# A change to a kernel

A Trainium2 kernel in raw Bass. Each change is traced through the code before it is run; then its result is given, and at the end why.

## The inputs

From the reference program:

~~~python
kernel_name = 'mk_flamingo_gated_d1_seqx_r8_34ac9a'
~~~

The reference program's inputs, by name, type and shape:

~~~text
x: float32 [16, 128, 256]
ctx_2048: float32 [16, 128, 256]
g_xattn: float32 [1]
g_ffn: float32 [1]
L0_xattn_ssm_kernel: float32 [16, 256]
L0_xattn_D: float32 [16]
L0_ffn_w_norm: float32 [256]
L0_ffn_w_router: float32 [256, 32]
L0_ffn_w_gate: float32 [32, 256, 176]
L0_ffn_w_up: float32 [32, 256, 176]
L0_ffn_w_down: float32 [32, 176, 256]
L0_ffn_sw_gate: float32 [256, 704]
L0_ffn_sw_up: float32 [256, 704]
L0_ffn_sw_down: float32 [704, 256]
L0_ffn_w_shared_gate: float32 [256, 1]
~~~

## The kernel

This version passes the check below. Parts that the changes do not touch are left out, as marked.

~~~python
from contextlib import ExitStack
import concourse.bass as bass
from concourse import mybir
F32 = mybir.dt.float32
F32R = mybir.dt.float32r
BF16 = mybir.dt.bfloat16
U32 = mybir.dt.uint32
ALU = mybir.AluOpType
ACT = mybir.ActivationFunctionType
AX = mybir.AxisListType
P = 128
B, S, L = 16, 128, 256
HD = 8
H = S // HD
G, GB = 4, 4
NP_ = H // 2
E, K, F = 32, 4, 176
FC = F // 2
CAP = 128
FS = 704
NF = FS // P
FR = FS - NF * P
NJ = NF + 1
ROW = L + E + 1
NR = E + 1
U = 8
ACCR = B * S + CAP
KPAD = 384
KVR = 8
HPARTS = 4
TILES_AT = [[4, 5], [6], [7, 8], [9], [10, 11], [12], [13, 14], [15]]
FAR = 1.0e6
LN_EPS, RMS_EPS = 1e-5, 1e-6
def flamingo_block(nc, x, ctx_in, g_xattn, g_ffn, ssm_kernel, ssm_D, w_norm, w_router, w_gate, w_up,
                   w_down, sw_gate, sw_up, sw_down, w_shared_gate, out):
    scratch_k = nc.dram_tensor("kernel_padded", [H, KPAD], F32).ap()
    buf = nc.dram_tensor("dispatched", [E * CAP, ROW], F32).ap()
    accs = [nc.dram_tensor(f"expert_sum{i}", [ACCR, L], F32).ap() for i in range(2)]
    with ExitStack() as stack:
        def sb(name, shape, dt=F32):
            return stack.enter_context(nc.sbuf_tensor(name, shape, dt))
        def ps(name, shape):
            return stack.enter_context(nc.psum_tensor(name, shape, F32))
        def sem(name):
            return stack.enter_context(nc.semaphore(name))
        x_sb = sb("x_sb", [P, B, L])
        KT, QT, TTN, KVN = 4096, 4096, H * L, KVR * 2 * GB * 2 * 48
        WGU, WD = 2 * 2 * F, 2 * L
        e_sizes = [U * WGU, U * WD, U * ROW, 2 * 2 * CAP, 2 * F, 2 * F, 2 * 2 * CAP, U * L]
        arena = sb("arena", [P, max(KT + QT + TTN + KVN, sum(e_sizes))])
        kT = arena[:, 0:KT].rearrange("m (g p e i) -> m g p e i", g=G, p=NP_, i=HD)
        qT = arena[:, KT:KT + QT].rearrange("l (g p e i) -> l g p e i", g=G, p=NP_, i=HD)
        TT = arena[:, KT + QT:KT + QT + TTN].rearrange("m (h l) -> m h l", h=H)
        o_kv = KT + QT + TTN
        kv = arena[:, o_kv:o_kv + KVN].rearrange("m (p e n) -> m p e n", p=KVR, n=48)
        e_parts, at = [], 0
        for n in e_sizes:
            e_parts.append(arena[:, at:at + n])
            at += n
        wgu = e_parts[0].rearrange("p (e c f) -> p e c f", e=U, c=2)
        wd = e_parts[1].rearrange("p (e c f) -> p e c f", e=U, c=2)
        xe = e_parts[2].rearrange("p (e r) -> p e r", e=U)
        xeT = e_parts[3].rearrange("p (e c n) -> p e c n", e=2, c=2)
        sge = e_parts[4].rearrange("p (e f) -> p e f", e=2)
        ae = e_parts[5].rearrange("p (e f) -> p e f", e=2)
        aeT = e_parts[6][0:FC].rearrange("p (e c n) -> p e c n", e=2, c=2)
        ye = e_parts[7].rearrange("p (e l) -> p e l", e=U)
        ctx_st = sb("ctx_st", [P, GB, L])
        q_st = sb("q_st", [P, GB, L])
        Z = sb("Z", [P, 2, 16, HD, HD])
        oT = sb("oT", [P, 2 * GB, S])
        LO, HI = 0, 1
        def split(name, shape, more=0):
            with nc.sbuf_tensor(name + "_raw", [P, shape[0] * shape[1] + more], F32) as raw:
                pass
            low = sb(name + "_low", [P] + shape, F32R)
            high = sb(name + "_high", [P] + shape, F32R)
            return raw, (low, high)
        xnT = [sb("xnT_" + n, [P, 2, GB * S], F32R) for n in ("low", "high")]
        raw, act = split("act", [NJ, GB * S], H * L - NJ * GB * S)
        act_raw = raw[:, 0:NJ * GB * S].rearrange("p (j n) -> p j n", j=NJ)
        hankel = raw[:, 0:H * L].rearrange("m (h l) -> m h l", l=L)
        rows = sb("rows", [P, GB, ROW])
        silu_s = ctx_st[:, 0:2].rearrange("p a l -> p (a l)")
        lgT = ctx_st[:, 2:4].rearrange("p a l -> p (a l)")
        raw, swgu = split("swgu", [2, 2 * FS])
        swgu_raw = raw[:].rearrange("p (c f) -> p c f", c=2)
        raw, swd = split("swd", [NJ, L])
        swd_raw = raw[:].rearrange("p (j l) -> p j l", j=NJ)
        raw, wr = split("wr", [2, P])
        wr_raw = raw[:].rearrange("p (c e) -> p c e", c=2)
        wsg = sb("wsg", [P, 2])
        wn = sb("wn", [P, 2])
        lg = sb("lg", [P, GB, NR])
        ident = sb("ident", [P, P])
# ... lines 96 to 125 left out
        M = sb("M", [P, GB, E], BF16)
# ... lines 127 to 131 left out
        dsu = sb("dsu", [P, GB * K], U32)
        ide = sb("ide", [P, U], U32)
        def f32(ap):
            return ap.bitcast(F32)
        Y = ps("Y", [P, 4, 512])
        pg = ps("pg", [P, 512])
        pu = ps("pu", [P, 512])
        pd = ps("pd", [P, 2, L])
        pm = ps("pm", [P, 512])
        tbank = [pg[:], pu[:], pd[:].rearrange("p a l -> p (a l)"), pm[:]]
        Y0 = Y[:, 0:2, :].rearrange("p a (b l) -> p (a b) l", l=L)
        Y1 = Y[:, 2:4, :]
        names = """send_open wait_held ker_in gate_in wr_in wr_ready wn_in sw_in swd_in w_high w_low kpad_out buf_init acc_init
            out_done consts ident_ready kp_zero kp_ready z_ready tanh_done stats_ready rq_ready powed q_ready tr1_done
            k_evac q_evac flip_done tt_ready kv_ready conv_done y_used o_ready oT_done x1_ready base_coef
            base_ready xn_ready xn_tr xnT_high xnT_ready lgT_done lgT_ready lg_done topk_ready exp_done rows_ready m_ready
            rank_done dst_ready dispatched gate_done up_done silu_done act_ready act_high act_low down_done down_used dve_step pool_step
            e_tr e_xT e_gu e_silu e_act e_atr e_aT e_y e_yout fin_add fin_load""".split()
        s = {n: sem(n) for n in names}
        x_sem = [sem(f"x_in{g}") for g in range(G)]
        ctx_sem = [sem(f"ctx_in{i}") for i in range(GB)]
        hankel_sem = [sem(f"hankel_in{i}") for i in range(HPARTS)]
        disp_sem = s["dispatched"]
        w_sem = [sem(f"w_in{i}") for i in range(U)]
        xe_sem = [sem(f"xe_in{i}") for i in range(U)]
        add_sem = [sem(f"added{i}") for i in range(2)]
        facc = [sem(f"acc_in{i}") for i in range(4)]
        CREDIT = 2
        def done(e):
            return e + (CREDIT + 1)
        def free(e):
            return e + (CREDIT - 1)
        def s_done(n):
            return n + 2
        def s_free(n):
            return n + 1
        def added(k):
            return 16 * k + 16
        block = stack.enter_context(nc.Block())
        @block.sync
        def _(sp):
            sp.wait_ge(s["kp_zero"], 1)
            sp.dma_start(kp[:, P - 1:P - 1 + L], ssm_kernel).then_inc(s["ker_in"], 16)
            sp.dma_start(d_sb[:], ssm_D.rearrange("(h o) -> h o", o=1)).then_inc(s["ker_in"], 16)
            def load_x(g):
                sp.dma_start(x_sb[:, GB * g:GB * g + GB, :],
                             x[GB * g:GB * g + GB].rearrange("b s l -> s b l")).then_inc(x_sem[g], 16)
            load_x(0)
            for b in range(GB):
                sp.dma_start(ctx_st[:, b, :], ctx_in[b]).then_inc(ctx_sem[b], 16)
            sp.wait_ge(s["kp_ready"], 1)
# ... lines 183 to 185 left out
            for i in range(HPARTS):
                h0, hn = i * H // HPARTS, H // HPARTS
                sp.dma_start(hankel[:, h0:h0 + hn, :],
                             bass.AP(scratch_k.tensor, scratch_k.offset + h0 * KPAD, [[1, P], [KPAD, hn], [1, L]])
                             ).then_inc(hankel_sem[i], 16)
            load_x(2)
# ... lines 192 to 209 left out
            sp.dma_start(buf.rearrange("(e p) r -> p e r", p=P), zrow[:].rearrange("p (o r) -> p o r", o=1).broadcast_to([P, E, ROW])).then_inc(s["buf_init"], 16)
            for a in accs:
                sp.dma_start(a.rearrange("(n p) l -> p n l", p=P),
                             zrow[:, 0:L].rearrange("p (o r) -> p o r", o=1).broadcast_to([P, ACCR // P, L])).then_inc(s["acc_init"], 16)
            def weights(e, slot):
                sp.dma_start(wgu[:, slot, :, 0:F], w_gate[bass.ds(e, 1)].rearrange("o (p c) f -> p (o c) f", c=2)).then_inc(w_sem[slot], 16)
                sp.dma_start(wgu[:, slot, :, F:2 * F], w_up[bass.ds(e, 1)].rearrange("o (p c) f -> p (o c) f", c=2)).then_inc(w_sem[slot], 16)
                sp.dma_start(wd[0:FC, slot, :, :], w_down[bass.ds(e, 1)].rearrange("o (p c) f -> p (o c) f", c=2)).then_inc(w_sem[slot], 16)
            sp.wait_ge(s["conv_done"], NP_ * G)
            sp.wait_ge(s["o_ready"], NP_ * G)
            for e in range(U):
                weights(e, e)
            sp.wait_ge(disp_sem, 16 * GB * K * G)
            for e in range(U):
                sp.dma_start(xe[:, e, :], buf[e * CAP:(e + 1) * CAP, :]).then_inc(xe_sem[e], 16)
            with sp.Fori(1, E // U) as i:
                for u in range(U):
                    sp.wait_ge(s["e_y"], done(U * i + (u - U)))
                    weights(i * U + u, u)
                    sp.wait_ge(s["e_yout"], done(U * i + (u - U)))
                    sp.dma_start(xe[:, u, :], buf[bass.ds((i * U + u) * CAP, CAP), :]).then_inc(xe_sem[u], 16)
            sp.wait_ge(add_sem[0], added(E // 2 - 1))
            sp.wait_ge(add_sem[1], added(E // 2 - 1))
            for g in range(G):
                for i in range(2):
                    sp.dma_start(arena[:, (2 * g + i) * GB * L:(2 * g + i + 1) * GB * L].rearrange("p (b l) -> p b l", l=L),
                                 accs[i][g * GB * P:(g + 1) * GB * P, :].rearrange("(b p) l -> p b l", p=P)).then_inc(facc[g], 16)
            for g in range(G):
                sp.wait_ge(s["fin_add"], g + 1)
                sp.dma_start(out[GB * g:GB * g + GB].rearrange("b s l -> s b l"), x_sb[:, GB * g:GB * g + GB, :]).then_inc(s["out_done"], 16)
            sp.wait_ge(s["out_done"], 16 * G)
        @block.gpsimd
        def _(pool):
            step = [0]
            def link(ins):
                step[0] += 1
                ins.then_inc(s["pool_step"], 1)
                pool.wait_ge(s["pool_step"], step[0])
            link(pool.memset(kp, 0.0))
            pool.sem_inc(s["kp_zero"], 1)
            link(pool.memset(ident[:], 0.0))
            link(pool.affine_select(out=ident[:], in_=ident[:], compare_op=ALU.not_equal, fill=1.0, base=0,
                                    pattern=[[-1, P]], channel_multiplier=1))
            pool.sem_inc(s["ident_ready"], 1)
            link(pool.memset(neg_half[:], -0.5))
            link(pool.memset(wr_raw[:, :, NR:], 0.0))
            last_slot = pool.to_reg(E * CAP - 1)
            last_row = pool.to_reg(ACCR - 1)
            def rsqrt(dst_, src_, sem_, n):
                pool.tensor_tensor(dst_, src_, neg_half[:, 0:n], ALU.pow).then_inc(sem_, 1)
            pool.memset(flip[:], 0.0).then_inc(s["pool_step"], 1)
            step[0] += 1
# ... lines 262 to 264 left out
            def query_scales(g):
                pool.wait_ge(s["stats_ready"], g + 1)
                rsqrt(rq[:, GB * g:GB * g + GB], vq[:, GB * g:GB * g + GB], s["rq_ready"], GB)
# ... lines 268 to 280 left out
            def products(g, p):
                k = kT[:, bass.ds(g, 1), p].rearrange("m o e i -> m (o e) i")
                o = kv[:, p % KVR].rearrange("m e (a r t) -> m e a r t", a=3, r=4)
                for blk, (lo, hi) in enumerate(((0, 0), (0, 4), (4, 4))):
                    i0 = k[:, :, lo:lo + 4].rearrange("m e (r t) -> m e r t", t=1).broadcast_to([P, 16, 4, 4])
                    i1 = k[:, :, hi:hi + 4].rearrange("m e (t r) -> m e t r", t=1).broadcast_to([P, 16, 4, 4])
                    ins = pool.tensor_tensor(o[:, :, blk], i0, i1, ALU.mult)
                ins.then_inc(s["kv_ready"], 1)
# ... lines 289 to 294 left out
            def send(g):
                pool.wait_ge(s["dst_ready"], g + 1)
                pool.wait_ge(s["rows_ready"], g + 1)
                pool.sem_inc(s["send_open"], 1)
                for b in range(GB):
                    for k in range(K):
                        pool.indirect_dma_start(buf, bass.IndirectOffsetOnAxis(ap=dsu[:, b * K + k:b * K + k + 1], axis=0),
                                                rows[:, b, :], None, bounds_check=last_slot, oob_is_err=False
                                                ).then_inc(disp_sem, 16)
            def scales(g):
                pool.wait_ge(s["x1_ready"], g + 1)
                rsqrt(rs[:], vs[:], s["powed"], 2 * GB)
            def act_low(gs, js):
                for j in js:
                    w = min(P, FS - j * P)
                    pool.wait_ge(s["act_high"], NJ * gs + j + 1)
                    pool.tensor_tensor(act[LO][0:w, j, :], act_raw[0:w, j, :], f32(act[HI][0:w, j, :]), ALU.subtract
                                       ).then_inc(s["act_low"], 1)
            def next_products(g, first, end):
                for p in range(first, end):
                    pool.wait_ge(s["conv_done"], NP_ * g + p + 1)
                    products(g + 1, p)
            pool.wait_ge(s["k_evac"], 2 * GB)
            next_products(0, 0, NP_ // 2)
            def low(ready, low_, raw, high):
                pool.wait_ge(s["w_high"], ready)
                pool.tensor_tensor(low_, raw, f32(high), ALU.subtract).then_inc(s["w_low"], 1)
            low(1, wr[LO][:], wr_raw, wr[HI][:])
            scales(0)
# ... lines 324 to 329 left out
            next_products(0, NP_ // 2, NP_)
            with pool.Fori(1, G - 1) as g:
                send(g - 1)
                next_products(g, 0, NP_ // 2)
                act_low(g - 1, range(2))
                scales(g)
                act_low(g - 1, range(2, NJ))
                next_products(g, NP_ // 2, NP_)
            send(G - 2)
            act_low(G - 2, range(2))
            scales(G - 1)
            act_low(G - 2, range(2, NJ))
            send(G - 1)
            pool.wait_ge(s["acc_init"], 32)
            def add(i, u, first):
                pool.wait_ge(s["e_yout"], done(U * i + u))
                if not first:
                    pool.wait_ge(add_sem[u % 2], added(U // 2 * i + (u // 2 - 1)))
                pool.sem_inc(s["send_open"], 1)
                pool.indirect_dma_start(accs[u % 2], bass.IndirectOffsetOnAxis(ap=ide[:, u:u + 1], axis=0),
                                        ye[:, u, :], None, compute_op=ALU.add, bounds_check=last_row
                                        ).then_inc(add_sem[u % 2], 16)
            for u in range(U):
                add(0, u, u < 2)
            with pool.Fori(1, E // U) as i:
                for u in range(U):
                    add(i, u, False)
        @block.scalar
        def _(act_e):
            def evac_inputs(t):
                g, b = t // GB, t % GB
                act_e.wait_ge(s["tr1_done"], t + 1)
                act_e.activation(kT[:, g].rearrange("m p (c b h) i -> m c p b (h i)", c=2, b=GB)[:, :, :, b],
                                 tbank[b][:, 0:2 * P].rearrange("m (c p r) -> m c p r", c=2, p=NP_), ACT.Copy
                                 ).then_inc(s["k_evac"], 1)
                act_e.activation(qT[:, g].rearrange("m p (h c b) i -> m c (p h) b i", c=2, b=GB)[:, :, :, b],
                                 tbank[b][:, 2 * P:4 * P].rearrange("m (c h i) -> m c h i", c=2, i=HD), ACT.Copy
                                 ).then_inc(s["q_evac"], 1)
            for t in range(GB):
# ... lines 369 to 374 left out
            act_e.activation(wr_raw[:, :, E], wsg[:], ACT.Copy).then_inc(s["wr_ready"], 1)
            def silu_chunk(gs, j):
                act_e.wait_ge(s["gate_done"], NJ * gs + j + 1)
                act_e.wait_ge(s["act_ready"], s_free(NJ * gs + j))
                if j < NF:
                    ins = act_e.activation(silu_s[:], pg[:], ACT.Silu)
                else:
                    ins = act_e.activation(silu_s[P - FR:P, :], pg[0:FR, :], ACT.Silu)
                ins.then_inc(s["silu_done"], 1)
            def act_high(gs, j):
                w = min(P, FS - j * P)
                act_e.wait_ge(s["act_ready"], s_done(NJ * gs + j))
                act_e.activation(act[HI][0:w, j, :], act_raw[0:w, j, :], ACT.Copy).then_inc(s["act_high"], 1)
            def shared_parts(gs):
                for j in range(NJ):
                    silu_chunk(gs, j)
                    act_high(gs, j)
            def xn_parts(g):
                for c in range(2):
                    act_e.wait_ge(s["xn_tr"], 2 * g + c + 1)
                    act_e.activation(xnT[HI][:, c], Y1[:, c, :], ACT.Copy,
                                     scale=wn[:, c:c + 1]).then_inc(s["xnT_high"], 1)
                act_e.wait_ge(s["lgT_done"], g + 1)
                act_e.activation(lgT[:], pm[:], ACT.Copy).then_inc(s["lgT_ready"], 1)
            def base_rows(g):
                act_e.wait_ge(s["base_coef"], g + 1)
                for b in range(GB):
                    xb = x_sb[:, bass.ds(g * GB + b, 1), :].rearrange("p o l -> p (o l)")
                    ins = act_e.activation(xb, xb, ACT.Identity, bias=bb[:, b:b + 1], scale=ba[:, b:b + 1])
                ins.then_inc(s["base_ready"], 1)
            def exps(g):
                act_e.wait_ge(s["topk_ready"], g + 1)
                for b in range(GB):
                    act_e.activation(ex[:, b, :], lg[:, b, 0:E], ACT.Exp, bias=nmx[:, b:b + 1],
                                     accum_out=esum[:, b:b + 1])
                act_e.activation(ez[:], lg[:, :, E], ACT.Exp, scale=-1.0).then_inc(s["exp_done"], 1)
# ... lines 411 to 432 left out
            shared_parts(G - 1)
            def e_xT(e, u):
                act_e.wait_ge(s["e_tr"], e + 1)
                act_e.wait_ge(s["e_gu"], free(e))
                for c in range(2):
                    ins = act_e.activation(xeT[:, u % 2, c, :], Y[:, 2 + u % 2, c * P:(c + 1) * P], ACT.Copy,
                                           scale=wn[:, c:c + 1])
                ins.then_inc(s["e_xT"], 1)
            def e_step(i, u, last=False):
                if not last:
                    e_xT(U * i + (u + 1), u + 1)
                act_e.wait_ge(s["e_gu"], done(U * i + u))
                act_e.wait_ge(s["e_act"], free(U * i + u))
                act_e.activation(sge[:, u % 2, :], Y[:, u % 2, 0:F], ACT.Silu).then_inc(s["e_silu"], 1)
            act_e.sem_inc(s["e_xT"], CREDIT)
            e_xT(0, 0)
# ... lines 449 to 454 left out
        def _(dve):
            def chain(base):
                n = [0]
                def link(ins):
                    n[0] += 1
                    ins.then_inc(s["dve_step"], 1)
                    dve.wait_ge(s["dve_step"], base + n[0])
                link.n = n
                return link
            def x_tile(g, b):
                return x_sb[:, bass.ds(g * GB + b, 1), :].rearrange("p o l -> p (o l)")
# ... lines 466 to 468 left out
            dve.wait_ge(s["ker_in"], 32)
            dve.tensor_tensor(kp[:, P - 1:P], kp[:, P - 1:P], d_sb[:], ALU.add).then_inc(s["kp_ready"], 1)
            def q_stats(g):
                dve.wait_ge(x_sem[g], 16)
                for b in range(GB * g, GB * g + GB):
                    ins = dve.bn_stats(st6[:, b, :], x_sb[:, b, :])
                link0(ins)
                for b in range(GB * g, GB * g + GB):
                    ins = dve.bn_aggr(mvq[:, b, :], st6[:, b, :])
                link0(ins)
                dve.tensor_scalar(vq[:, GB * g:GB * g + GB], mvq[:, GB * g:GB * g + GB, 1], LN_EPS, None, ALU.add
                                  ).then_inc(s["stats_ready"], 1)
            def query(t):
                dve.wait_ge(s["rq_ready"], t // GB + 1)
                if t >= GB:
                    dve.wait_ge(s["tr1_done"], t - GB + 1)
                dve.tensor_scalar(q_st[:, t % GB, :], x_sb[:, t, :], mvq[:, t, 0:1], rq[:, t:t + 1],
                                  ALU.subtract, ALU.mult).then_inc(s["q_ready"], 1)
# ... lines 487 to 511 left out
            def reduce(g, p):
                dve.wait_ge(s["y_used"], NP_ * g + p + 1)
                dve.tensor_reduce(oT[:, :, 2 * HD * p:2 * HD * (p + 1)].rearrange("l e (a j) -> l a e j", a=2),
                                  Z[:, p % 2].rearrange("l (a e) j t -> l a e j t", a=2), AX.X, ALU.add).then_inc(s["o_ready"], 1)
            def act_chunk(gs, j):
                dve.wait_ge(s["silu_done"], s_done(NJ * gs + j))
                if j < NF:
                    dve.wait_ge(s["up_done"], NF * gs + j + 1)
                    ins = dve.tensor_tensor(act_raw[:, j, :], silu_s[:], pu[:], ALU.mult)
                else:
                    ins = dve.tensor_tensor(act_raw[0:FR, j, :], silu_s[P - FR:P, :], pg[P - FR:P, :], ALU.mult)
                ins.then_inc(s["act_ready"], 1)
            def act_low(gs, j):
                w = min(P, FS - j * P)
                dve.wait_ge(s["act_high"], NJ * gs + j + 1)
                dve.tensor_tensor(act[LO][0:w, j, :], act_raw[0:w, j, :], f32(act[HI][0:w, j, :]), ALU.subtract
                                  ).then_inc(s["act_low"], 1)
            def down_evac(gs, half):
                dve.wait_ge(s["down_done"], 2 * gs + half + 1)
                dve.wait_ge(s["base_ready"], gs + 1)
                for b in range(2 * half, 2 * half + 2):
                    ins = dve.scalar_tensor_tensor(out=x_tile(gs, b), in0=pd[:, b % 2, :], scalar=sgf[:, b:b + 1],
                                                   in1=x_tile(gs, b), op0=ALU.mult, op1=ALU.add)
                ins.then_inc(s["down_used"], 1)
            NL = 23
            def tokens(g, shared, last=False):
                link = chain(n0 + NL * g)
                dve.wait_ge(s["oT_done"], g + 1)
# ... lines 540 to 542 left out
                link(ins)
                dve.sem_inc(s["wait_held"], 1)
                for b in range(GB):
                    ins = dve.bn_stats(st6[:, b, :], x_tile(g, b))
                link(ins)
                dve.sem_inc(s["wait_held"], 1)
                for b in range(GB):
                    ins = dve.bn_aggr(mv[:, b, :], st6[:, b, :])
                link(ins)
                dve.tensor_scalar(vs[:, 1], mv[:, :, 1], 1.0 + RMS_EPS, RMS_EPS * LN_EPS, ALU.mult, ALU.add)
                dve.tensor_scalar(vs[:, 0], mv[:, :, 1], LN_EPS, None, ALU.add).then_inc(s["x1_ready"], 1)
                if shared:
                    act_chunk(g - 1, 3)
# ... lines 556 to 578 left out
                link(dve.tensor_copy(lg[:], pm[:].rearrange("p (b n) -> p b n", b=GB)[:, :, 0:NR]))
                dve.sem_inc(s["wait_held"], 1)
                for b in range(GB):
                    ins = dve.max(mx[:, b, :], lg[:, b, 0:E])
# ... lines 583 to 591 left out
                with nc.allow_low_precision(reason="sums of zeros and at most one 1"):
                    dve.tensor_reduce(M[:], oh[:].rearrange("p b k e -> p b e k"), AX.X, ALU.add).then_inc(s["m_ready"], 1)
                if shared:
                    down_evac(g - 1, 0)
# ... lines 596 to 612 left out
                link(dve.tensor_reduce(dst[:], pk[:], AX.X, ALU.add))
                dve.tensor_copy(dsu[:], dst[:].rearrange("p b k -> p (b k)")).then_inc(s["dst_ready"], 1)
                if shared:
                    down_evac(g - 1, 1)
# ... lines 617 to 631 left out
            dve.wait_ge(s["tanh_done"], 1)
            tokens(0, False)
            def group(g, last):
                reduce(g, 0)
                for p in range(2, NP_):
                    mult(g, p)
                    reduce(g, p - 1)
                    if p % 2 == 0:
                        act_chunk(g - 1, p // 2 - 1)
                reduce(g, NP_ - 1)
                tokens(g, True, last)
            with dve.Fori(1, G - 1) as g:
                group(g, False)
            group(G - 1, True)
            for j in range(NJ):
                act_chunk(G - 1, j)
                act_low(G - 1, j)
            down_evac(G - 1, 0)
            down_evac(G - 1, 1)
            for n in ("e_act", "e_aT", "e_yout"):
                dve.sem_inc(s[n], CREDIT)
            def e_act(e, u):
                dve.wait_ge(s["e_silu"], e + 1)
                dve.wait_ge(s["e_atr"], free(e))
                dve.tensor_tensor(ae[:, u % 2, :], sge[:, u % 2, :], Y[:, u % 2, F:2 * F], ALU.mult).then_inc(s["e_act"], 1)
            def e_aT(e, u):
                dve.wait_ge(s["e_atr"], done(e))
                dve.wait_ge(s["e_y"], free(e))
                dve.tensor_copy(aeT[:, u % 2], (pg, pu)[u % 2][0:FC, 0:2 * CAP].rearrange("f (c n) -> f c n", c=2)
                                ).then_inc(s["e_aT"], 1)
            def e_yout(i, u, first):
                e = U * i + u
                if not first:
                    dve.wait_ge(add_sem[u % 2], added(U // 2 * i + (u // 2 - U // 2)))
                dve.wait_ge(s["e_y"], done(e))
                dve.tensor_copy(ide[:, u:u + 1], xe[:, u, ROW - 1:ROW])
                dve.tensor_scalar(ye[:, u, :], (pd[:, 0, :], pm[:, 0:L])[u % 2], xe[:, u, bass.ds(e + L, 1)], None,
                                  ALU.mult).then_inc(s["e_yout"], 1)
            def e_step(i, u, first=False, last=False):
                e = U * i + u
                if not last or u + 2 < U:
                    e_act(e + 2, u + 2)
                if not last or u + 1 < U:
                    e_aT(e + 1, u + 1)
                e_yout(i, u, first)
            e_act(0, 0)
            e_act(1, 1)
            e_aT(0, 0)
            for u in range(U):
                e_step(0, u, first=True)
            with dve.Fori(1, E // U - 1) as i:
                for u in range(U):
                    e_step(i, u)
            for u in range(U):
                e_step(E // U - 1, u, last=True)
            for g in range(G):
                dve.wait_ge(facc[g], 32)
                xs = x_sb[:, GB * g:GB * g + GB, :].rearrange("p b l -> p (b l)")
                for i in range(2):
                    a = arena[:, (2 * g + i) * GB * L:(2 * g + i + 1) * GB * L]
                    if i:
                        dve.wait_ge(s["fin_load"], g + 1)
                    dve.tensor_tensor(xs, xs, a, ALU.add).then_inc(s["fin_add" if i else "fin_load"], 1)
        @block.tensor
        def _(pe):
            pe.wait_ge(s["ident_ready"], 1)
            def input_transposes(t):
                b = t % GB
                pe.wait_ge(ctx_sem[b], 16 * (t // GB + 1))
                pe.wait_ge(s["q_ready"], t + 1)
                if t >= GB:
                    pe.wait_ge(s["q_evac"], t - GB + 1)
                for c in range(2):
                    pe.transpose(tbank[b][:, c * P:(c + 1) * P], ctx_st[:, b, c * P:(c + 1) * P], ident[:])
                for c in range(2):
                    ins = pe.transpose(tbank[b][:, (2 + c) * P:(3 + c) * P], q_st[:, b, c * P:(c + 1) * P], ident[:])
                ins.then_inc(s["tr1_done"], 1)
            for t in range(GB):
                input_transposes(t)
            for n in range(8):
# ... lines 712 to 715 left out
                pe.matmul(Y[:, n % 4, :], flip[:], hankel[:, 2 * n:2 * n + 2, :].rearrange("m h l -> m (h l)"),
                          start=True, stop=True).then_inc(s["flip_done"], 1)
            def conv(g, p, first=False):
                pe.wait_ge(s["kv_ready"], NP_ * g + p + 1)
                if p >= 2:
                    pe.wait_ge(s["y_used"], NP_ * g + p - 1)
                elif not first:
                    pe.wait_ge(s["x1_ready"], g) if p == 0 else pe.wait_ge(s["xnT_ready"], 2 * g)
                for hh in range(2):
                    h = 2 * p + hh
                    yv = Y[:, 2 * (p % 2) + hh, :].rearrange("l (c b n) -> l c b n", c=2, b=GB)[:, :, :, 0:48]
                    kvv = kv[:, p % KVR].rearrange("m (c b h) n -> m c b h n", c=2, b=GB)[:, :, :, hh]
                    pe.matmul(yv[:, 0], TT[:, h, 0:P], kvv[:, 0], start=True, stop=True)
                    pe.matmul(yv[:, 1], TT[:, h, P:L], kvv[:, 0], start=True, stop=False)
                    ins = pe.matmul(yv[:, 1], TT[:, h, 0:P], kvv[:, 1], start=False, stop=True)
                ins.then_inc(s["conv_done"], 1)
            PARTS = ((HI, HI), (HI, LO), (LO, HI))
            def split_product(out_, operands):
                n = len(PARTS) * len(operands)
                for k in range(n):
                    lhsT, rhs = operands[k // len(PARTS)]
                    a, b = PARTS[k % len(PARTS)]
                    ins = pe.matmul(out_, lhsT(a), rhs(b), start=(k == 0), stop=(k == n - 1))
                return ins
            def columns(w, c, o):
                return (lambda part: w[part][:, c, o:o + P]), (lambda part: xnT[part][:, c, :])
            def gate_up(gs, j):
                pe.wait_ge(s["silu_done"], s_free(NJ * gs + j))
                pe.wait_ge(s["xnT_ready"], 2 * gs + 2)
                if j == 0:
                    pe.wait_ge(s["act_ready"], s_free(NJ * gs))
                first = j * P if j < NF else 2 * NF * P
                split_product(pg[:], [columns(swgu, c, first) for c in range(2)]).then_inc(s["gate_done"], 1)
                if j < NF:
                    pe.wait_ge(s["act_ready"], s_free(NJ * gs + j))
                    split_product(pu[:], [columns(swgu, c, (NF + j) * P) for c in range(2)]).then_inc(s["up_done"], 1)
            def down(gs, half):
                pe.wait_ge(s["act_low"], NJ * gs + NJ)
                pe.wait_ge(s["down_used"], s_free(2 * gs + half))
                for b in range(2 * half, 2 * half + 2):
                    def chunk(j):
                        w = min(P, FS - j * P)
                        return (lambda part: act[part][0:w, j, b * S:(b + 1) * S]), (lambda part: swd[part][0:w, j, :])
                    ins = split_product(pd[:, b % 2, :], [chunk(j) for j in range(NJ)])
                ins.then_inc(s["down_done"], 1)
            def out_tr(g):
                pe.wait_ge(s["o_ready"], NP_ * g + NP_)
                for b in range(GB):
                    for c in range(2):
                        ins = pe.transpose(Y0[:, b, c * P:(c + 1) * P], oT[:, c * GB + b, :], ident[:])
                ins.then_inc(s["oT_done"], 1)
            def xn_transposes(g):
                pe.wait_ge(s["xn_ready"], g + 1)
                for c in range(2):
                    for b in range(GB):
                        ins = pe.transpose(Y1[:, c, b * S:(b + 1) * S], rows[:, b, c:L:2], ident[:])
                    ins.then_inc(s["xn_tr"], 1)
            def logits(g):
                pe.wait_ge(s["xnT_ready"], 2 * g + 2)
                ins = split_product(pm[:], [columns(wr, c, 0) for c in range(2)])
                ins.then_inc(s["lgT_done"], 1)
            def logit_transposes(g):
                pe.wait_ge(s["lgT_ready"], g + 1)
                for b in range(GB):
                    ins = pe.transpose(pm[:, b * P:(b + 1) * P], lgT[:, b * S:(b + 1) * S], ident[:])
                ins.then_inc(s["lg_done"], 1)
            def rank(g):
                pe.wait_ge(s["m_ready"], g + 1)
                for b in range(GB):
                    o = pm[:, b * E:(b + 1) * E]
                    pe.matmul(o, tri[:], M[:, b, :], start=True, stop=(b == 0))
                    for a in range(b):
                        pe.matmul(o, ones[:], M[:, a, :], start=False, stop=(a == b - 1))
                for a in range(GB):
                    ins = pe.matmul(pm[:, GB * E:(GB + 1) * E], ones[:], M[:, a, :], start=(a == 0), stop=(a == GB - 1))
                ins.then_inc(s["rank_done"], 1)
# ... lines 792 to 805 left out
            pe.wait_ge(s["w_low"], 5)
            def group(g, last):
                for p in range(2, NP_):
                    conv(g, p)
                    if p % 2 == 0:
                        gate_up(g - 1, p // 2 - 1)
                out_tr(g)
                for j in range(3, NJ):
                    gate_up(g - 1, j)
                xn_transposes(g)
                if not last:
                    conv(g + 1, 0)
                logits(g)
                if not last:
                    conv(g + 1, 1)
                logit_transposes(g)
                down(g - 1, 0)
                rank(g)
                down(g - 1, 1)
            with pe.Fori(1, G - 1) as g:
                group(g, False)
            group(G - 1, True)
            for j in range(NJ):
                gate_up(G - 1, j)
            down(G - 1, 0)
            down(G - 1, 1)
            for n in ("e_gu", "e_atr", "e_y"):
                pe.sem_inc(s[n], CREDIT)
            pe.wait_ge(s["down_used"], s_done(2 * G - 1))
            pe.wait_ge(s["dst_ready"], G)
            def x_tr(e, i, u):
                pe.wait_ge(xe_sem[u], 16 * i + 16)
                pe.wait_ge(s["e_xT"], free(e))
                for c in range(2):
                    ins = pe.transpose(Y[:, 2 + u % 2, c * P:(c + 1) * P], xe[:, u, c:L:2], ident[:])
                ins.then_inc(s["e_tr"], 1)
            def gate_up_e(e, i, u):
                pe.wait_ge(w_sem[u], 48 * i + 48)
                pe.wait_ge(s["e_xT"], done(e))
                pe.wait_ge(s["e_act"], free(e))
                for c in range(2):
                    ins = pe.matmul(Y[:, u % 2, 0:2 * F], xeT[:, u % 2, c, :], wgu[:, u, c, :], start=(c == 0), stop=(c == 1))
                ins.then_inc(s["e_gu"], 1)
            def a_tr(e, u):
                pe.wait_ge(s["e_act"], done(e))
                pe.wait_ge(s["e_aT"], free(e))
                for c in range(2):
                    ins = pe.transpose((pg, pu)[u % 2][0:FC, c * CAP:(c + 1) * CAP], ae[:, u % 2, c:F:2], ident[:])
                ins.then_inc(s["e_atr"], 1)
            def down_e(e, u):
                pe.wait_ge(s["e_aT"], done(e))
                pe.wait_ge(s["e_yout"], free(e))
                for c in range(2):
                    ins = pe.matmul((pd[:, 0, :], pm[:, 0:L])[u % 2], aeT[:, u % 2, c, :], wd[0:FC, u, c, :],
                                    start=(c == 0), stop=(c == 1))
                ins.then_inc(s["e_y"], 1)
            def at(i, u):
                return U * i + u, i + u // U, u % U
            def e_step(i, u, last):
                for ahead, part in ((3, x_tr), (2, gate_up_e)):
                    if not last or u + ahead < U:
                        part(*at(i, u + ahead))
                if not last or u + 1 < U:
                    a_tr(at(i, u + 1)[0], (u + 1) % U)
                down_e(at(i, u)[0], u)
            x_tr(*at(0, 0))
            x_tr(*at(0, 1))
            gate_up_e(*at(0, 0))
            x_tr(*at(0, 2))
            gate_up_e(*at(0, 1))
            a_tr(0, 0)
            with pe.Fori(0, E // U - 1) as i:
                for u in range(U):
                    e_step(i, u, False)
            for u in range(U):
                e_step(E // U - 1, u, True)
_INS = ['x', 'ctx_2048', 'g_xattn', 'g_ffn', 'L0_xattn_ssm_kernel', 'L0_xattn_D', 'L0_ffn_w_norm', 'L0_ffn_w_router',
        'L0_ffn_w_gate', 'L0_ffn_w_up', 'L0_ffn_w_down', 'L0_ffn_sw_gate', 'L0_ffn_sw_up', 'L0_ffn_sw_down',
        'L0_ffn_w_shared_gate']
def kernel(**inputs):
    import numpy as _np
    import concourse.bacc as _bacc
    from concourse import mybir as _mybir
    from concourse.bass_utils import run_bass_kernel_spmd as _run
    nc = _bacc.Bacc("TRN2", target_bir_lowering=False, num_devices=1)
    arrays, args = {}, []
    for name in _INS:
        a = _np.ascontiguousarray(inputs[name])
        arrays[f"in_{name}_dram"] = a
        args.append(nc.dram_tensor(f"in_{name}_dram", a.shape, _mybir.dt.from_np(a.dtype), kind="ExternalInput").ap())
    args.append(nc.dram_tensor("out_0_dram", (B, S, L), F32, kind="ExternalOutput").ap())
    flamingo_block(nc, *args)
    r = _run(nc, [arrays], core_ids=[0])
    return r.results[0]["out_0_dram"]
~~~

## The check

Each version is built for the chip and then run in the instruction-level simulator with its race detector on. The run must end, and the outputs must be finite and agree with the reference within bounds. A version can fail by a data race, a semaphore race, a deadlock, NaN or inf, wrong values, a read of memory that it has not written, or a refusal by the build. The simulator fills memory that was never written with NaN and refuses most reads of bytes that still belong to an earlier tile. The race detector takes semaphore waits and drains, with what follows from them, as order. Queue order serves between TensorE's matmuls and transposes, except in the row-tile case below; on another engine it does not order a compute instruction's write after an earlier compute instruction's read, whatever the distance. It also counts as data races, when nothing orders them, two engines on one PSUM bank and 32-partition quadrant, reads included; two matmuls from different row tiles of one tiling mode into one bank and quadrant; and two Pool instructions in which different Q7 cores both read or both write the same 16 partitions, the cores being counted from each operand's start partition. A wait on an engine's compute instruction covers its earlier compute instructions. Most reads of SBUF or PSUM bytes last written under another tensor's name are refused, padding included.

## Change 1, to the kernel above

~~~diff
--- before.py
+++ after.py
@@ -65,6 +65,7 @@
         ae = e_parts[5].rearrange("p (e f) -> p e f", e=2)
         aeT = e_parts[6][0:FC].rearrange("p (e c n) -> p e c n", e=2, c=2)
         ye = e_parts[7].rearrange("p (e l) -> p e l", e=U)
+        sum0 = arena[:, 0:B * L].rearrange("p (i b l) -> p i b l", i=2 * G, b=2)
         ctx_st = sb("ctx_st", [P, GB, L])
         q_st = sb("q_st", [P, GB, L])
         Z = sb("Z", [P, 2, 16, HD, HD])
@@ -80,6 +81,7 @@
         raw, act = split("act", [NJ, GB * S], H * L - NJ * GB * S)
         act_raw = raw[:, 0:NJ * GB * S].rearrange("p (j n) -> p j n", j=NJ)
         hankel = raw[:, 0:H * L].rearrange("m (h l) -> m h l", l=L)
+        sum1 = raw[:, 0:B * L].rearrange("p (i b l) -> p i b l", i=2 * G, b=2)
         rows = sb("rows", [P, GB, ROW])
         silu_s = ctx_st[:, 0:2].rearrange("p a l -> p (a l)")
         lgT = ctx_st[:, 2:4].rearrange("p a l -> p (a l)")
@@ -146,7 +148,7 @@
             k_evac q_evac flip_done tt_ready kv_ready conv_done y_used o_ready oT_done x1_ready base_coef
             base_ready xn_ready xn_tr xnT_high xnT_ready lgT_done lgT_ready lg_done topk_ready exp_done rows_ready m_ready
             rank_done dst_ready dispatched gate_done up_done silu_done act_ready act_high act_low down_done down_used dve_step pool_step
-            e_tr e_xT e_gu e_silu e_act e_atr e_aT e_y e_yout fin_add fin_load""".split()
+            e_tr e_xT e_gu e_silu e_act e_atr e_aT e_y e_yout fin_add sum1_added""".split()
         s = {n: sem(n) for n in names}
         x_sem = [sem(f"x_in{g}") for g in range(G)]
         ctx_sem = [sem(f"ctx_in{i}") for i in range(GB)]
@@ -155,7 +157,8 @@
         w_sem = [sem(f"w_in{i}") for i in range(U)]
         xe_sem = [sem(f"xe_in{i}") for i in range(U)]
         add_sem = [sem(f"added{i}") for i in range(2)]
-        facc = [sem(f"acc_in{i}") for i in range(4)]
+        facc0 = [sem(f"sum0_in{i}") for i in range(2 * G)]
+        facc1 = [sem(f"sum1_in{i}") for i in range(2 * G)]
         CREDIT = 2
         def done(e):
             return e + (CREDIT + 1)
@@ -165,8 +168,12 @@
             return n + 2
         def s_free(n):
             return n + 1
+        TAIL = 4
+        def sum_of(u, last):
+            return u % 2 if not last or u < U - TAIL else 0
         def added(k):
             return 16 * k + 16
+        ALL0, ALL1 = E // 2 + TAIL // 2 - 1, E // 2 - TAIL // 2 - 1
         block = stack.enter_context(nc.Block())
         @block.sync
         def _(sp):
@@ -228,16 +235,16 @@
                     weights(i * U + u, u)
                     sp.wait_ge(s["e_yout"], done(U * i + (u - U)))
                     sp.dma_start(xe[:, u, :], buf[bass.ds((i * U + u) * CAP, CAP), :]).then_inc(xe_sem[u], 16)
-            sp.wait_ge(add_sem[0], added(E // 2 - 1))
-            sp.wait_ge(add_sem[1], added(E // 2 - 1))
-            for g in range(G):
-                for i in range(2):
-                    sp.dma_start(arena[:, (2 * g + i) * GB * L:(2 * g + i + 1) * GB * L].rearrange("p (b l) -> p b l", l=L),
-                                 accs[i][g * GB * P:(g + 1) * GB * P, :].rearrange("(b p) l -> p b l", p=P)).then_inc(facc[g], 16)
-            for g in range(G):
-                sp.wait_ge(s["fin_add"], g + 1)
-                sp.dma_start(out[GB * g:GB * g + GB].rearrange("b s l -> s b l"), x_sb[:, GB * g:GB * g + GB, :]).then_inc(s["out_done"], 16)
-            sp.wait_ge(s["out_done"], 16 * G)
+            sp.wait_ge(add_sem[1], added(ALL1))
+            for i in range(2 * G):
+                sp.dma_start(sum1[:, i], accs[1][i * 2 * P:(i + 1) * 2 * P, :].rearrange("(b p) l -> p b l", p=P)).then_inc(facc1[i], 16)
+            sp.wait_ge(add_sem[0], added(ALL0))
+            for i in range(2 * G):
+                sp.dma_start(sum0[:, i], accs[0][i * 2 * P:(i + 1) * 2 * P, :].rearrange("(b p) l -> p b l", p=P)).then_inc(facc0[i], 16)
+            for i in range(2 * G):
+                sp.wait_ge(s["fin_add"], i + 1)
+                sp.dma_start(out[2 * i:2 * i + 2].rearrange("b s l -> s b l"), x_sb[:, 2 * i:2 * i + 2, :]).then_inc(s["out_done"], 16)
+            sp.wait_ge(s["out_done"], 16 * 2 * G)
         @block.gpsimd
         def _(pool):
             step = [0]
@@ -341,19 +348,25 @@
             act_low(G - 2, range(2, NJ))
             send(G - 1)
             pool.wait_ge(s["acc_init"], 32)
-            def add(i, u, first):
+            def add(i, u, first=False, last=False):
+                a = sum_of(u, last)
+                k = U // 2 * i + u // 2
+                if last and u >= U - TAIL:
+                    k = U // 2 * i + u - (U - TAIL) // 2
                 pool.wait_ge(s["e_yout"], done(U * i + u))
                 if not first:
-                    pool.wait_ge(add_sem[u % 2], added(U // 2 * i + (u // 2 - 1)))
+                    pool.wait_ge(add_sem[a], added(k - 1))
                 pool.sem_inc(s["send_open"], 1)
-                pool.indirect_dma_start(accs[u % 2], bass.IndirectOffsetOnAxis(ap=ide[:, u:u + 1], axis=0),
+                pool.indirect_dma_start(accs[a], bass.IndirectOffsetOnAxis(ap=ide[:, u:u + 1], axis=0),
                                         ye[:, u, :], None, compute_op=ALU.add, bounds_check=last_row
-                                        ).then_inc(add_sem[u % 2], 16)
+                                        ).then_inc(add_sem[a], 16)
             for u in range(U):
-                add(0, u, u < 2)
-            with pool.Fori(1, E // U) as i:
+                add(0, u, first=u < 2)
+            with pool.Fori(1, E // U - 1) as i:
                 for u in range(U):
-                    add(i, u, False)
+                    add(i, u)
+            for u in range(U):
+                add(E // U - 1, u, last=True)
         @block.scalar
         def _(act_e):
             def evac_inputs(t):
@@ -684,14 +697,16 @@
                     e_step(i, u)
             for u in range(U):
                 e_step(E // U - 1, u, last=True)
-            for g in range(G):
-                dve.wait_ge(facc[g], 32)
-                xs = x_sb[:, GB * g:GB * g + GB, :].rearrange("p b l -> p (b l)")
-                for i in range(2):
-                    a = arena[:, (2 * g + i) * GB * L:(2 * g + i + 1) * GB * L]
-                    if i:
-                        dve.wait_ge(s["fin_load"], g + 1)
-                    dve.tensor_tensor(xs, xs, a, ALU.add).then_inc(s["fin_add" if i else "fin_load"], 1)
+            def add_sum(i, part, sem_):
+                dve.wait_ge(sem_, 16)
+                xs = x_sb[:, 2 * i:2 * i + 2, :]
+                return dve.tensor_tensor(xs, xs, part[:, i], ALU.add)
+            for i in range(2 * G):
+                ins = add_sum(i, sum1, facc1[i])
+            ins.then_inc(s["sum1_added"], 1)
+            dve.wait_ge(s["sum1_added"], 1)
+            for i in range(2 * G):
+                add_sum(i, sum0, facc0[i]).then_inc(s["fin_add"], 1)
         @block.tensor
         def _(pe):
             pe.wait_ge(s["ident_ready"], 1)
@@ -733,12 +748,13 @@
             def split_product(out_, operands):
                 n = len(PARTS) * len(operands)
                 for k in range(n):
-                    lhsT, rhs = operands[k // len(PARTS)]
+                    if k % len(PARTS) == 0:
+                        lhsT, rhs = operands[k // len(PARTS)]()
                     a, b = PARTS[k % len(PARTS)]
                     ins = pe.matmul(out_, lhsT(a), rhs(b), start=(k == 0), stop=(k == n - 1))
                 return ins
             def columns(w, c, o):
-                return (lambda part: w[part][:, c, o:o + P]), (lambda part: xnT[part][:, c, :])
+                return lambda: ((lambda part: w[part][:, c, o:o + P]), (lambda part: xnT[part][:, c, :]))
             def gate_up(gs, j):
                 pe.wait_ge(s["silu_done"], s_free(NJ * gs + j))
                 pe.wait_ge(s["xnT_ready"], 2 * gs + 2)
@@ -750,13 +766,15 @@
                     pe.wait_ge(s["act_ready"], s_free(NJ * gs + j))
                     split_product(pu[:], [columns(swgu, c, (NF + j) * P) for c in range(2)]).then_inc(s["up_done"], 1)
             def down(gs, half):
-                pe.wait_ge(s["act_low"], NJ * gs + NJ)
+                pe.wait_ge(s["act_low"], NJ * gs + NJ - 1)
                 pe.wait_ge(s["down_used"], s_free(2 * gs + half))
                 for b in range(2 * half, 2 * half + 2):
                     def chunk(j):
+                        if b == 2 * half and j == NJ - 1:
+                            pe.wait_ge(s["act_low"], NJ * gs + NJ)
                         w = min(P, FS - j * P)
                         return (lambda part: act[part][0:w, j, b * S:(b + 1) * S]), (lambda part: swd[part][0:w, j, :])
-                    ins = split_product(pd[:, b % 2, :], [chunk(j) for j in range(NJ)])
+                    ins = split_product(pd[:, b % 2, :], [lambda j=j: chunk(j) for j in range(NJ)])
                 ins.then_inc(s["down_done"], 1)
             def out_tr(g):
                 pe.wait_ge(s["o_ready"], NP_ * g + NP_)
@@ -828,11 +846,8 @@
             for j in range(NJ):
                 gate_up(G - 1, j)
             down(G - 1, 0)
-            down(G - 1, 1)
             for n in ("e_gu", "e_atr", "e_y"):
                 pe.sem_inc(s[n], CREDIT)
-            pe.wait_ge(s["down_used"], s_done(2 * G - 1))
-            pe.wait_ge(s["dst_ready"], G)
             def x_tr(e, i, u):
                 pe.wait_ge(xe_sem[u], 16 * i + 16)
                 pe.wait_ge(s["e_xT"], free(e))
@@ -871,8 +886,10 @@
             x_tr(*at(0, 0))
             x_tr(*at(0, 1))
             gate_up_e(*at(0, 0))
+            down(G - 1, 1)
             x_tr(*at(0, 2))
             gate_up_e(*at(0, 1))
+            pe.wait_ge(s["down_used"], s_done(2 * G - 1))
             a_tr(0, 0)
             with pe.Fori(0, E // U - 1) as i:
                 for u in range(U):
~~~

### Trace

1. Hunks in the diff's order.
 - `sum0 = arena[:, 0:B * L]`: columns 0..4095 viewed as 8 parts of [2, 256].
 - `sum1 = raw[:, 0:B * L]`: the same view over the act raw tensor.
 - Semaphores: `fin_load` becomes `sum1_added`; four `facc` become `facc0` and `facc1`, eight each.
 - `TAIL`, `sum_of`, `ALL0`, `ALL1`: new counts for `add_sem`.
 - SP tail: waits on `add_sem[1]`, loads sum1, waits on `add_sem[0]`, loads sum0, writes eight output parts.
 - Pool `add`: the last four experts go to `accs[0]`, and the last trip is peeled.
 - DVE tail: two passes over `x_sb` with `sum1_added` between them.
 - PE `split_product`/`columns`: operands become callables.
 - PE `down`: first waits for `act_low` at NJ-1, with the full wait before the last chunk.
 - PE tail: `down(G - 1, 1)` moves behind `gate_up_e(*at(0, 0))`, the `down_used` wait moves before `a_tr`, and the `dst_ready` wait is removed.

2. Sizes. NJ = 6, so the raw act tensor has 6*512 + (16*256 - 3072) = 4096 columns, and B*L = 4096 fits exactly. The arena's wgu part alone is 8*704 = 5632 columns, so sum0 lies inside wgu. The semaphore lists give 73 names plus 30 others before and 42 after, 115 in all. The hardware has 256 per core.

3. Does sum1 overwrite act data that PE still reads? raw shares bytes with act low and the first 1024 columns of act high. The loads follow `sp.wait_ge(add_sem[1], added(ALL1))`, which needs expert 27's add. That add needs `e_yout`, then `e_y`, which PE issues after both `down` calls of group 3. DVE then reads the sum under the name raw, as the DMA wrote it. The order holds.

4. Pool counts. E = 32. `ALL0` = 16+2-1 = 17, target 288 = 18 adds; `ALL1` = 13, target 224 = 14 adds. Experts 0..27 split 14 and 14, and experts 28..31 add 4 to sum 0, giving 18 and 14. In the last trip (i = 3), u = 0..3 give k = 12, 12, 13, 13, and u = 4..7 give 14, 15, 16, 17. Each waits for 16*k, every earlier add to that accumulator. First trip: u = 0, 1 skip the wait, and u = 2 gives k = 1, target 16. Middle trip i = 1, u = 0: k = 4, target 64. Each accumulating DMA waits for its predecessor on the same tensor, as the Trainium skill's DMA rules ask of accumulating DMAs.

5. Does DVE `e_yout` still wait for the right add? At i = 3, u = 7 it waits on `add_sem[1]` for added(12+3-4) = added(11) = 192, which is expert 23's add. No expert below 28 was rerouted, and 192 is below the final 224. Slot reuse is closed.

6. DVE tail. The first pass updates x_sb in eight parts. The last instruction increments `sum1_added`, and its wait covers the earlier ones, so the second pass reads finished data. sum0 loads wait for all 18 adds, after the last `gate_up_e`, so wgu is no longer being read. Part i covers rows 256*i to 256*i+255, two batches, matching `out[2 * i:2 * i + 2]`; `out_done` ends at 16*8.

7. Late binding in `split_product`. `columns` closes over its own arguments. `lambda j=j: chunk(j)` fixes j, and b is read inside the same loop turn. Operands are renewed at k % 3 == 0, so the matmul order is unchanged. Can `act_low` at 6*gs+5 name the wrong chunks? One engine serves each gs, in order of j. DVE's first increment for gs = 3 follows `down_evac(2, 1)`, hence Pool's eighteenth. Chunks 0..4 are ready, and the wait inside `chunk` guards chunk 5 in both halves.

8. The removed `dst_ready` wait. `x_tr` waits on `xe_sem[u]`. SP issues those loads after `disp_sem` reaches 16*GB*K*G, and Pool's last `send` waited for `dst_ready` at 4. The order survives through that chain.

9. The moved `down(G - 1, 1)`. PE now issues `down(3, 0)`, the three credits, `x_tr(0)`, `x_tr(1)`, `gate_up_e(0)`, and only then `down(3, 1)`. What does `gate_up_e(0)` need?
 - `w_sem[0]` at 48: three weight loads, issued after conv_done and o_ready. It can arrive.
 - `pe.wait_ge(s["e_xT"], done(e))`, value 3: ACT gives CREDIT = 2, then `e_xT(0, 0)` adds one once `e_tr` is 1 and `e_gu` is at least free(0) = 1. PE has supplied 2 to `e_gu` and `x_tr(0)` supplies `e_tr`. It can arrive.
 - `pe.wait_ge(s["e_act"], free(e))`: free(0) = 0+2-1 = 1. `e_act` starts at 0.

10. Who raises `e_act` to 1? The printed increments are DVE's `dve.sem_inc(s[n], CREDIT)` over ("e_act", "e_aT", "e_yout") and the tensor_tensor in DVE's `e_act`. Both stand after `down_evac(G - 1, 0)` and `down_evac(G - 1, 1)` in DVE's stream. The diff leaves that part alone.

11. Can DVE reach its credit? `down_evac(3, 1)` begins with `dve.wait_ge(s["down_done"], 2 * gs + half + 1)`, value 8. `down_done` gets one per `down`. Groups 0..2 give 6, and `down(3, 0)` makes 7. The eighth comes only from `down(3, 1)`, which sits behind `gate_up_e(0)` on PE. A wait blocks its engine's stream, so DVE holds at down_done = 7, short of 8, and PE holds at e_act = 0, short of 1.

12. Could the credit arrive elsewhere? Of kernel, mult and tokens some lines are left out, among them ACT's closing expert loop. The printed credit block gives `e_act` exactly 2, which `done` and `free` count on, so no other source is indicated. In the old order `down(G - 1, 1)` preceded every expert wait, which let DVE go on to its credits. `x_tr(0)` and `x_tr(1)` need no DVE credit; only `gate_up_e(0)` does.

13. Weighing. The adds, sums and callables close. The PE tail forms a cycle on every schedule: PE's `gate_up_e(0)` waits for DVE's `e_act` credit, and DVE waits for PE's `down(3, 1)`. It is met before any of the new final sums run. The forecast is that the run stops with PE and DVE waiting on each other.

Verdict before the run: it deadlocks (chance of passing: 3 in 100).

### Result

The version deadlocked.

~~~text
DeadlockException: Deadlock detected!
simulate(): machine quiescent with 13 timeline(s) still parked — deadlock:
  Core 0: DVE waits for PE, PE waits for DVE.
  The program has branches, so an instruction said to be still to come may never run.
  Core 0: DVE is stuck at I-2186 (EventSemaphore, just before kernel.py:546): down_done (Sem158) is 7 and must be >= 8. PE I-3578 (Matmult, kernel.py:754) would add 1, but comes 38 instructions after I-3538, where PE is stuck.
  Core 0: PE is stuck at I-3538 (Matmult, kernel.py:862): e_act (Sem166) is 0 and must be >= 1. DVE I-2189 (EventSemaphore, just after kernel.py:546) would add 2, but comes 3 instructions after I-2186, where DVE is stuck; 24 more instructions would add to it.
  Core 0: PL is stuck at I-724 (EventSemaphore, just before kernel.py:360): e_yout (Sem170) is 0 and must be >= 3. DVE I-2191 (EventSemaphore, just before kernel.py:669) would add 2, but comes 5 instructions after I-2186, where DVE is stuck; 24 more instructions would add to it.
  Core 0: SP is stuck at I-3907 (FusedRegOps, just before kernel.py:222): e_y (Sem169) is 2 and must be >= 3. PE I-3634 (Matmult, kernel.py:874) would add 1, but comes 64 instructions after I-3538, where PE is stuck; 15 more instructions would add to it.
  Core 0: ACT is stuck at I-1127 (RegisterAlu, just before kernel.py:459): e_gu (Sem164) is 2 and must be >= 3. PE I-3539 (Matmult, kernel.py:862) would add 1, but comes 1 instruction after I-3538, where PE is stuck; 15 more instructions would ad
~~~

## Trying a fix

Steps 9 to 11 found it: DVE lacks `down_done` 8 (has 7), PE lacks `e_act` 1 (has 0). The Pool, SP and ACT lines follow; ACT's is cut. A repair must grant DVE's credits before `down_evac(G - 1, 1)`; restoring PE's order would undo the change.

~~~diff
--- before.py
+++ after.py
@@ -660,8 +660,8 @@
                 act_chunk(G - 1, j)
                 act_low(G - 1, j)
+            for n in ("e_act", "e_aT", "e_yout"):
+                dve.sem_inc(s[n], CREDIT)
             down_evac(G - 1, 0)
             down_evac(G - 1, 1)
-            for n in ("e_act", "e_aT", "e_yout"):
-                dve.sem_inc(s[n], CREDIT)
             def e_act(e, u):
                 dve.wait_ge(s["e_silu"], e + 1)
~~~

PE gets 2 on `e_act`, passes `gate_up_e(0)` and reaches `down(G - 1, 1)`. Counts stay. Bank 0 of `Y` is free: `down(G - 1, 0)` waited for DVE's last `act_low`, behind the printed reads of `Y`. `pg`, `pd` and `pm` stay guarded by the `down_used` wait before `a_tr(0, 0)`. The remaining risk is a fault in the final sums, which this run never reached, or an early access in a left-out line; both look small. Chance of passing: 87 in 100.

The patched version passed the check.

The pass confirms that the patch cures the cycle. No overlap or part of the change is given up, and no order is added; the patched version was not run on a chip. "A repair must grant DVE's credits" says too much: of the three credits only that of `e_act` was needed, and by the printed code a `down(G - 1, 1)` placed after the first two `x_tr` calls but before `gate_up_e(*at(0, 0))` would break the cycle as well (not run). "restoring PE's order would undo the change" holds only for moving `down(G - 1, 1)`. No hunk was tested alone.

## Why change 1 failed

The deciding rule comes from the code and the message: a wait holds every later instruction of its engine, here a credit as well as the work.

In the passing kernel both last `down` calls preceded every expert wait on PE, so DVE could finish both evacuations and then give its credits.

The Trainium skill's page on debugging hangs counts unsatisfiable semaphore waits among the causes, so a chip would hang too (not run).

The trace in hindsight. The forecast was right, and steps 9 to 11 decided it. One count is false. Step 2 says "30 others before and 42 after, 115 in all". The lists hold 4 + 4 + 4 + 8 + 8 + 2 = 30 without `facc`, so 34 others before and 46 after, and 73 + 46 = 119, still under 256. Step 12 leaned on left-out lines for the absence of another early `e_act` source. The message supports it: the next addition that it names is the DVE credit of 2. The sums, add counts and callables of steps 3 to 8 stand unchanged in the patched version, whose pass supports closing them.

To carry over. When work is moved behind a wait on one engine, find who raises that semaphore and check whether the raising engine must first wait for the moved work, start-up credits included.
